# Layer 0 slot path: scheduling of the first one-hot selection tiles on the Vector engine around the slot/dense branch

A Trainium2 kernel in raw Bass, reviewed for correctness before it was run.

## The reference

~~~python
import numpy as np
import jax
import jax.numpy as jnp
def _softmax(x, axis=-1):
    return jax.nn.softmax(x, axis=axis)
def _gelu(x):
    return jax.nn.gelu(x, approximate=True)
def _silu(x):
    return jax.nn.silu(x)
def _sigmoid(x):
    return jax.nn.sigmoid(x)
def _layernorm(x, axis=-1, eps=1e-05):
    m = jnp.mean(x, axis=axis, keepdims=True)
    v = jnp.var(x, axis=axis, keepdims=True)
    return (x - m) / jnp.sqrt(v + eps)
def _scatter_add(tgt, idx, src, axis=0):
    return tgt.at[idx].add(src)
def _segment_sum(src, seg, n):
    return jax.ops.segment_sum(src, seg, n)
kernel_name = 'mk_adj_preln_d4_adj_r2_5a9217'
def setup_inputs(seed: int=0):
    np.random.seed(seed)
    _w = jnp.asarray
    def _rec_inputs():
        import jax
        import jax.numpy as jnp
        _gk = jax.random.key(seed)
        x = 0.0002141 + 1 * jax.random.normal(jax.random.fold_in(_gk, 1), (2048, 128), jnp.float32)
        _a = jax.random.bernoulli(jax.random.fold_in(_gk, 2), 0.000976562, (2048, 2048))
        _af = _a.astype(jnp.float32)
        adj = _af
        return (x, adj)
    x, adj = _rec_inputs()
    def _L0_gnn_setup():
        import jax, jax.numpy as jnp
        import numpy as np
        N = 3072
        IN_F = 128
        OUT_F = 128
        H = 4
        OUT_PER_HEAD = OUT_F // H
        ALPHA = 0.2
        NEG_BIG = -9000000000000000.0
        key = jax.random.key(seed)
        k1, k2, k3, k4 = jax.random.split(key, 4)
        h_mat = jax.random.normal(k1, (N, IN_F), dtype=jnp.float32)
        adj = (jax.random.uniform(k2, (N, N)) < 0.05).astype(jnp.float32)
        weight = jax.random.normal(k3, (IN_F, H * OUT_PER_HEAD), dtype=jnp.float32) * (1.0 / np.sqrt(IN_F))
        att_weight = jax.random.normal(k4, (H, 2 * OUT_PER_HEAD), dtype=jnp.float32) * (1.0 / np.sqrt(OUT_PER_HEAD))
        return {'h_mat': h_mat, 'adj': adj, 'weight': weight, 'att_weight': att_weight}
    _L0_gnn_all = _L0_gnn_setup()
    _L0_gnn_in = {k: v for k, v in _L0_gnn_all.items() if k in ('weight', 'att_weight')}
    del _L0_gnn_all
    def _L1_gnn_setup():
        import jax, jax.numpy as jnp
        import numpy as np
        N, E, D = (4096, 4096, 128)
        key = jax.random.key(seed)
        k1, k2 = jax.random.split(key)
        X = jax.random.normal(k1, (N, D), dtype=jnp.float32)
        H = jax.random.uniform(k2, (N, E), dtype=jnp.float32)
        return {'X': X, 'H': H}
    _L1_gnn_all = _L1_gnn_setup()
    _L1_gnn_in = {k: v for k, v in _L1_gnn_all.items() if k in ()}
    del _L1_gnn_all
    def _L2_gnn_setup():
        import jax, jax.numpy as jnp
        import numpy as np
        N, C_IN, C_OUT, K = (4096, 128, 128, 3)
        key = jax.random.key(seed)
        k1, k2, k3 = jax.random.split(key, 3)
        x = jax.random.normal(k1, (N, C_IN), dtype=jnp.float32)
        L = jax.random.normal(k2, (N, N), dtype=jnp.float32) / np.sqrt(N).astype(np.float32)
        W = jax.random.normal(k3, (K, C_OUT, C_IN), dtype=jnp.float32) / np.sqrt(C_IN).astype(np.float32)
        return {'x': x, 'L': L, 'W': W}
    _L2_gnn_all = _L2_gnn_setup()
    _L2_gnn_in = {k: v for k, v in _L2_gnn_all.items() if k in ('W',)}
    del _L2_gnn_all
    def _L3_gnn_setup():
        import jax, jax.numpy as jnp
        import numpy as np
        N_NODE = 2048
        N_FEA_IN = 128
        N_FEA_OUT = 128
        key = jax.random.key(seed)
        k_x, k_a, k_w, k_att = jax.random.split(key, 4)
        stdv_w = 1.0 / np.sqrt(N_FEA_OUT)
        stdv_a = 1.0 / np.sqrt(2 * N_FEA_OUT)
        X = jax.random.normal(k_x, (N_NODE, N_FEA_IN), dtype=jnp.float32)
        A = jax.random.uniform(k_a, (N_NODE, N_NODE), dtype=jnp.float32)
        W = jax.random.uniform(k_w, (N_FEA_IN, N_FEA_OUT), minval=-stdv_w, maxval=stdv_w, dtype=jnp.float32)
        a = jax.random.uniform(k_att, (1, 2 * N_FEA_OUT), minval=-stdv_a, maxval=stdv_a, dtype=jnp.float32)
        return {'X': X, 'A': A, 'W': W, 'a': a}
    _L3_gnn_all = _L3_gnn_setup()
    _L3_gnn_in = {k: v for k, v in _L3_gnn_all.items() if k in ('W', 'a')}
    del _L3_gnn_all
    return {'x': x, 'adj': adj, 'L0_gnn_weight': _L0_gnn_in['weight'], 'L0_gnn_att_weight': _L0_gnn_in['att_weight'], 'L2_gnn_W': _L2_gnn_in['W'], 'L3_gnn_W': _L3_gnn_in['W'], 'L3_gnn_a': _L3_gnn_in['a']}
def reference(x, adj, L0_gnn_weight, L0_gnn_att_weight, L2_gnn_W, L3_gnn_W, L3_gnn_a):
    import jax
    import jax.numpy as jnp
    def _L0_gnn_ref(h_mat, adj, weight, att_weight):
        import jax, jax.numpy as jnp
        import numpy as np
        N = 3072
        IN_F = 128
        OUT_F = 128
        H = 4
        OUT_PER_HEAD = OUT_F // H
        ALPHA = 0.2
        NEG_BIG = -9000000000000000.0
        n = h_mat.shape[0]
        wh = jnp.matmul(h_mat, weight).reshape(n, H, OUT_PER_HEAD)
        a_src = att_weight[:, :OUT_PER_HEAD]
        a_dst = att_weight[:, OUT_PER_HEAD:]
        logit_parent = jnp.einsum('nhf,hf->nh', wh, a_src)
        logit_child = jnp.einsum('nhf,hf->nh', wh, a_dst)
        e = jax.nn.leaky_relu(logit_parent[:, None, :] + logit_child[None, :, :], ALPHA)
        att = jnp.where(adj[..., None] > 0, e, NEG_BIG)
        att = jax.nn.softmax(att, axis=1)
        h_prime = jnp.einsum('njh,jhf->nhf', att, wh)
        return h_prime.reshape(n, -1)
    def _L1_gnn_ref(X, H):
        import jax, jax.numpy as jnp
        import numpy as np
        N, E, D = (4096, 4096, 128)
        msg = jnp.matmul(H.T, X)
        inv_deg = 1.0 / H.sum(axis=0)
        inv_deg = jnp.where(jnp.isinf(inv_deg), 0.0, inv_deg)
        return msg * inv_deg[:, None]
    def _L2_gnn_ref(x, L, W):
        import jax, jax.numpy as jnp
        import numpy as np
        N, C_IN, C_OUT, K = (4096, 128, 128, 3)
        k = W.shape[0]
        T0 = x
        T1 = L @ x
        out = T0 @ W[0].T
        if k > 1:
            out = out + T1 @ W[1].T
        for j in range(2, k):
            T2 = 2.0 * (L @ T1) - T0
            out = out + T2 @ W[j].T
            T0, T1 = (T1, T2)
        return out
    def _L3_gnn_ref(X, A, W, a):
        import jax, jax.numpy as jnp
        import numpy as np
        N_NODE = 2048
        N_FEA_IN = 128
        N_FEA_OUT = 128
        XW = jnp.matmul(X, W)
        f = W.shape[1]
        s_col = jnp.matmul(XW, a[0, :f])
        s_row = jnp.matmul(XW, a[0, f:])
        Z1 = jax.nn.leaky_relu(s_row[:, None] + s_col[None, :], negative_slope=0.01)
        den = jnp.exp(Z1)
        num = jnp.matmul(A, den)
        att = jnp.where(num != 0, den / jnp.where(num != 0, num, 1.0), 0.0)
        H = jnp.matmul(A, jnp.matmul(att, XW))
        return H
    h = jnp.maximum(_layernorm(x, axis=-1), 0.0)
    x = x + _L0_gnn_ref(h, adj, L0_gnn_weight, L0_gnn_att_weight)
    h = jnp.maximum(_layernorm(x, axis=-1), 0.0)
    x = x + _L1_gnn_ref(h, adj)
    h = jnp.maximum(_layernorm(x, axis=-1), 0.0)
    x = x + _L2_gnn_ref(h, adj, L2_gnn_W)
    h = jnp.maximum(_layernorm(x, axis=-1), 0.0)
    x = x + _L3_gnn_ref(h, adj, L3_gnn_W, L3_gnn_a)
    return x
_drawn_inputs = setup_inputs
def setup_inputs(seed=0):
    import zlib
    import numpy as np
    out = dict(_drawn_inputs(seed))
    spreads = {}
    factors = {'L0_gnn_att_weight': 3.122}
    for name, (base, spread) in spreads.items():
        noise = np.random.default_rng([zlib.crc32(name.encode()), seed]).standard_normal(out[name].shape)
        drawn = base * np.exp(spread * noise) if base else spread * noise
        out[name] = jnp.asarray(drawn.astype(out[name].dtype))
    for name, factor in factors.items():
        out[name] = (out[name] * factor).astype(out[name].dtype)
    return out
~~~

## The kernel before

This version passed the check below.

Parts that the change does not touch are left out, as marked.

~~~python
import math
import concourse.bass as bass
from concourse import mybir
from contextlib import ExitStack
F32 = mybir.dt.float32
F32R = mybir.dt.float32r
I32 = mybir.dt.int32
BF16 = mybir.dt.bfloat16
ALU = mybir.AluOpType
ACT = mybir.ActivationFunctionType
AX_X = mybir.AxisListType.X
P = 128
N = 2048
T = N // P
D = 128
H = 4
F = D // H
F1 = F + 1
HALF = N // 2
HT = T // 2
GT = 4
NG = T // GT
BANK = 512
PW = 3 * D + 2
PC = 3 * D + 1
WC = H * F1 + H
WP = D + 2 * H
PG = -(-T // 3)
CHUNKS = ((0, 5), (5, 10), (10, 16))
NC = len(CHUNKS)
EPS = 1e-5
TAYLOR = 11
HALVINGS = 3
TINY = 1.2e-38
KB = 1024
LOW = 1.25
def gnn_stack(nc, x, adj, w0, att0, w2, w3, a3, out):
    ctx = ExitStack()
    with ctx:
        def at(name, kb, shape, dt=F32):
            return nc.alloc_sbuf_tensor_at(name, shape, dt, offset=int((kb + LOW) * KB))
        def sem(name):
            return ctx.enter_context(nc.semaphore(name))
        A = at("A", 0, [P, T, N], BF16)
        ATr = at("ATr", 0, [P, T, HALF], F32R)
        AT = at("AT", 64, [P, T, N], BF16)
        X = at("X", 128, [P, T, D])
        WX = at("WX", 136, [P, T, WC])
        WH = WX[:, :, 0:H * F1].rearrange("p t (h f) -> p t h f", f=F1)
        B = 144.5
# ... lines 51 to 69 left out
        O = at("O", B + 57, [P, T, H, F1])
# ... lines 71 to 73 left out
        G = [at(f"G_{b}", B + 4 * b, [P, T, P], BF16) for b in range(2)]
# ... lines 75 to 110 left out
        XW = at("XW", 204, [P, T, D + 2])
        CR = XW[:, :, D:D + 2]
# ... lines 113 to 135 left out
        def const(name, shape, dt=F32):
# ... lines 137 to 139 left out
            size = -(-size * (2 if dt == BF16 else 4) // 32) * 32
            t = nc.alloc_sbuf_tensor_at(name, shape, dt, offset=int(top[0]))
            top[0] += size
            return t
# ... lines 144 to 175 left out
        wsum = const("wsum", [P, H, F1])
        cmax = nc.alloc_sbuf_tensor_at("cmax", [P, T, H], F32, offset=int(top[0]))
        xwc = [const(f"xwc_{b}", [P, D]) for b in range(2)]
        c3 = const("c3", [P, T])
# ... lines 180 to 183 left out
        bank = [ctx.enter_context(nc.psum_tensor(f"bank{i}", [P, BANK], F32)) for i in range(8)]
# ... lines 185 to 291 left out
        CREDIT = {uv_free: 2, p_free: 2, oT_ready: 4, o_turned: 2, o_kept: 2, at_copied[0]: 2, at_copied[1]: 2, mm_copied: 2,
# ... lines 293 to 314 left out
        def within(it, ahead):
            return not isinstance(it, int) or 0 <= it + ahead < T
        def rounds(engine, lead, follow):
            lead(0, 0)
# ... lines 319 to 328 left out
        def steps(engine, lead, follow, turn=None):
            lead(0, 0, 0)
            for half in range(2):
# ... lines 332 to 338 left out
                if half == 0:
                    if turn is not None:
                        turn()
                    lead(T, 0, 0)
# ... lines 343 to 362 left out
        def _(pool):
# ... lines 364 to 380 left out
            def diagonal(dst, col, n):
                if not isinstance(n, int) or n >= 2:
                    pool.wait_ge(bc_bank, n - 1)
                if not isinstance(n, int):
                    apart(pool)
                nc.gpsimd.tensor_tensor(dst[:, :].rearrange("p (t q) -> p t q", q=P),
# ... lines 387 to 433 left out
            def row_diagonals(it, b):
                pool.wait_ge(rows_bank, it + 1)
                if not isinstance(it, int):
                    apart(pool)
                nc.gpsimd.tensor_tensor(rows[b % 2][:, :, :], ident[:, :].unsqueeze(1).to_broadcast([P, H, P]),
# ... lines 439 to 469 left out
            def over_all3():
# ... lines 471 to 479 left out
                def z_step(jt, s=None):
                    for q in range(2):
                        if s is not None:
                            pool.wait_ge(lo_ready, 2 * s + q + 1)
                            if not isinstance(s, int):
                                apart(pool)
                        nc.gpsimd.tensor_tensor(zb[q][:, :, :],
# ... lines 487 to 489 left out
                def lo_step(s, jt, b):
                    for q in range(2):
                        pool.wait_ge(den_ready, 2 * s + q + 1)
                        qs = slice(HT * q, HT * q + HT)
                        nc.gpsimd.tensor_tensor(den_lo[b][:, qs, :], zb[q][:, :, :], den_hi[b][:, qs, :].bitcast(F32),
                                                ALU.subtract).then_inc(lo_ready, 1)
                    if isinstance(jt, int) and jt == T - 1:
                        if s == T - 1:
                            z_step(0, s)
# ... lines 499 to 524 left out
        def _(act):
# ... lines 526 to 593 left out
            def copy_output(it):
                act.wait_ge(pc_used, it + 5)
                if not isinstance(it, int):
                    apart(act)
                nc.scalar.copy(Oc[:, bass.ds(it, 1), :, :].rearrange("p o h f -> p (o h f)"),
                               bank[7][:, 0:H * F1]).then_inc(oc_copied, 1)
            def previous_output(it, b):
                if not isinstance(it, int) or it > 0:
                    copy_output(it - 1)
            def by_slots():
# ... lines 604 to 607 left out
            def products(dst, number, columns, turned=None, projected=None):
                for q in range(NG):
                    act.wait_ge(acc_used, NG * number + q + 1)
                    with act.Fori(0, GT // 2) as g:
                        for b in range(2):
                            act.wait_ge(mm_bank, T * number + GT * q + 2 * g + b + 1)
                            nc.scalar.copy(dst[q % 2][:, bass.ds(2 * g + b, 1), 0:columns].rearrange("p o n -> p (o n)"),
                                           bank[b][:, 0:columns]).then_inc(mm_copied, 1)
                    if turned is not None and q >= 1:
                        turned(q - 1)
                    if turned is not None and q >= 2:
                        projected(q - 2)
                if turned is not None:
                    projected(NG - 2)
                    turned(NG - 1)
# ... lines 623 to 626 left out
            def wide_products(dst, number, turned=None, projected=None):
                for t in (1, 3):
                    odd_tile(t, T * number + (0 if number != 2 else t - 3))
                for q in range(NG):
                    act.wait_ge(acc_used, NG * number + q + 1)
                    for k in range(GT):
# ... lines 633 to 635 left out
                        if k % 2 == 1 and t + 4 < T:
                            odd_tile(t + 4, T * number + t + 1)
                    if turned is not None and q >= 1:
                        turned(q - 1)
                    if turned is not None and q >= 2:
                        projected(q - 2)
                if turned is not None:
                    projected(NG - 2)
                    turned(NG - 1)
# ... lines 645 to 723 left out
            def keep3(it, b):
                act.wait_ge(att3_used, 4 * it + 12)
                if not isinstance(it, int):
                    apart(act)
                nc.scalar.activation(Un[:, bass.ds(it, 1), :].rearrange("p o f -> p (o f)"), bank[6 + b][:, 0:D], ACT.Copy,
# ... lines 729 to 746 left out
        def _(pe):
            def broadcast(dg, n, b):
                pe.wait_ge(diag_ready, n + 1)
                if not isinstance(n, int) or n >= 2:
                    pe.wait_ge(bc_copied, n - 1)
                nc.tensor.matmul(bank[4 + b][:, :], ones[:, :], dg[b][:, :], start=True, stop=True).then_inc(bc_bank, 1)
# ... lines 753 to 873 left out
            def prepare(it, b):
                if not isinstance(it, int) or it < T - 1:
                    broadcast_rows(it + 1, (b + 1) % 4)
                    gather(it + 1, (b + 1) % 4)
            def slot_output(it, b):
                pe.wait_ge(pc_ready, it + 5)
                pe.wait_ge(w_copied, it + 3)
                if not isinstance(it, int) or it > 0:
                    pe.wait_ge(oc_copied, it)
                for h in range(H):
# ... lines 884 to 894 left out
            def product(adjacency, pieces, number, columns, turn=None, project=None):
                pe.wait_ge(pieces_ready, NG * number + NG)
                for q in range(NG):
                    with pe.Fori(0, GT // 2) as g:
                        for b in range(2):
# ... lines 900 to 904 left out
                            last.then_inc(mm_bank, 1)
                    if turn is not None and q >= 1:
                        turn(q - 1)
                    if turn is not None and q >= 2:
                        project(q - 2)
                if turn is not None:
                    project(NG - 2)
                    turn(NG - 1)
                    project(NG - 1)
            def wide_product(pieces, number, turn=None, project=None):
                pe.wait_ge(pieces_ready, NG * number + NG)
                for q in range(NG):
                    for k in range(GT):
# ... lines 918 to 923 left out
                        last.then_inc(mm_bank, 1)
                    if turn is not None and q >= 1:
                        turn(q - 1)
                    if turn is not None and q >= 2:
                        project(q - 2)
                if turn is not None:
                    project(NG - 2)
                    turn(NG - 1)
# ... lines 932 to 975 left out
            def over_all3():
# ... lines 977 to 985 left out
                def num_step(s, jt, b):
                    pe.wait_ge(lo_ready, 2 * s + 2)
                    pe.wait_ge(num_free, 2 * s + 2)
                    for kt in range(T):
                        if isinstance(s, int) and s % T == 0:
                            pe.wait_ge(atr_ready, s + kt + 1)
                        for part, den in enumerate((den_hi, den_lo)):
# ... lines 993 to 1070 left out
        def _(dve):
# ... lines 1072 to 1139 left out
                then(nc.vector.tensor_tensor(mcol[:, :, :], cmax[:, :, :], tcol[:, :, :], ALU.max))
            def first_half(it):
                dve.wait_ge(at_bank[0], it + 1)
                nc.vector.tensor_copy(AT[:, 0:HT, P * it:P * it + P],
                                      bankb[2 * (it % 2)][:, :].rearrange("p (j i) -> p j i", j=HT)
                                      ).then_inc(at_copied[0], 1)
                dve.wait_ge(edge_bank, it + 1)
                nc.vector.tensor_scalar(some[:, it, :], bank[6 + it % 2][:, 0:T], 0.0, None,
                                        ALU.is_gt).then_inc(some_ready, 1)
            def projected0(g):
                dve.wait_ge(wh_bank, g + 1)
                n = min(3, T - 3 * g)
                ts = slice(3 * g, 3 * g + n)
                b = bank[4 + g % 2][:, 0:WP * n].rearrange("p (t c) -> p t c", c=WP)
                nc.vector.tensor_copy(WH[:, ts, :, 0:F], b[:, :, 0:D].rearrange("p t (h f) -> p t h f", h=H))
                nc.vector.tensor_copy(pcol[:, ts, :], b[:, :, D:D + H])
                nc.vector.tensor_copy(ccol[:, ts, :], b[:, :, D + H:WP]).then_inc(wh_ready, 1)
            dve.wait_ge(w_loaded, 80)
            for k in range(2):
                then(nc.vector.tensor_tensor(w0a[:, :, :], W0[:, 0:D].rearrange("p (h f) -> p h f", h=H),
                                             attB[:, :, F * k:F * k + F], ALU.mult))
                then(nc.vector.tensor_reduce(W0[:, D + H * k:D + H * k + H], w0a[:, :, :], AX_X, ALU.add))
            dve.sem_inc(w0_ready, 1)
            for k in range(2):
                then(nc.vector.tensor_tensor(a3B[:, k, :], a3B[:, k, :], W3[:, 0:D], ALU.mult))
                then(nc.vector.tensor_reduce(W3[:, D + k:D + k + 1], a3B[:, k, :], AX_X, ALU.add))
            nc.vector.tensor_copy(a3B[:, :, :], W3[:, D:D + 2].unsqueeze(2).to_broadcast([P, 2, D])).then_inc(w3_ready, 1)
            dve.wait_ge(x_loaded, 16)
            for q in range(NG):
                moments(q)
            for q in range(NG):
                normal(0, q, h0)
            first_half(0)
            dve.wait_ge(w2T_banks, 1)
            then(nc.vector.tensor_copy(W2[:, :, :].rearrange("p k o -> p (k o)"), bank[4][:, 0:3 * D]))
            nc.vector.tensor_tensor(W2[:, 0, :], W2[:, 0, :], W2[:, 2, :], ALU.subtract).then_inc(w2_ready, 1)
            first_half(1)
            for g in range(3):
                projected0(g)
            first_half(2)
            for g in range(3, PG):
                projected0(g)
            dve.wait_ge(wh_ready, PG)
            then(nc.vector.tensor_copy(c1col[:, :, :].rearrange("p h t -> p t h"), ccol[:, :, :]))
            dve.sem_inc(logits_ready, 1)
            then(nc.vector.tensor_reduce(ext[:, 0:H], c1col[:, :, :], AX_X, ALU.max))
            then(nc.vector.tensor_reduce(ext[:, H:2 * H], c1col[:, :, :], AX_X, ALU.min))
            nc.vector.tensor_scalar(ext[:, H:2 * H], ext[:, H:2 * H], -1.0, None, ALU.mult).then_inc(ext_ready, 1)
            first_half(3)
            first_half(4)
            dve.wait_ge(wsum_bank, 1)
            nc.vector.tensor_copy(wsum[:, :, :].rearrange("p h f -> p (h f)"), bank[4][:, 0:H * F1]).then_inc(wsum_ready, 1)
            dve.wait_ge(ext_bank, 1)
            then(nc.vector.tensor_reduce(exm[:, :], bank[5][0:2 * H, 0:P], AX_X, ALU.max))
            nc.vector.tensor_scalar(exd[:, :], ident[0:2 * H, 0:2 * H], exm[:, 0:1], None, ALU.mult).then_inc(ext_ready, 1)
            first_half(5)
            dve.wait_ge(ext_bank, 2)
            then(nc.vector.tensor_copy(ctop[:, :], bank[5][:, 0:H]))
            Cs = ctop[:, :].unsqueeze(1).to_broadcast([P, T, H])
            then(nc.vector.tensor_tensor(qcol[:, :, :], pcol[:, :, :], Cs, ALU.add))
            then(nc.vector.tensor_scalar(qcol[:, :, :], qcol[:, :, :], 0.0, None, ALU.max))
            then(nc.vector.tensor_tensor(WX[:, :, H * F1:WC], ccol[:, :, :], Cs, ALU.subtract))
            dve.sem_inc(guard_ready, 1)
            then(nc.vector.tensor_scalar(cmin[:, :], bank[5][:, H:2 * H], -1.0, None, ALU.mult))
            then(nc.vector.tensor_tensor(spread[:, 0:H], ctop[:, :], cmin[:, :], ALU.subtract))
            then(nc.vector.tensor_reduce(spread[:, H:H + 1], spread[:, 0:H], AX_X, ALU.max))
            then(nc.vector.tensor_scalar(spread[:, H:H + 1], spread[:, H:H + 1], 60.0, None, ALU.is_gt))
            for it in range(6, T):
                first_half(it)
            dve.wait_ge(rank_bank, 1)
            nc.vector.tensor_copy(iota[:, :], bank[5][:, 0:P]).then_inc(iota_ready, 1)
            dve.wait_ge(iota_ready, 1)
            dve.wait_ge(rank_bank, 2)
            then(nc.vector.tensor_tensor(slots[:, :, :], bank[4][:, 0:T * T].rearrange("p (i j) -> p i j", j=T),
                                         some[:, :, :], ALU.mult))
            then(nc.vector.tensor_reduce(over[:, :], slots[:, :, :].rearrange("p i j -> p (i j)"), AX_X, ALU.max))
            then(nc.vector.tensor_scalar(over[:, :], over[:, :], float(P - 1), None, ALU.is_gt))
            then(nc.vector.tensor_tensor(over[:, :], over[:, :], spread[:, H:H + 1], ALU.max))
            dve.sem_inc(over_ready, 1)
            nc.vector.tensor_copy(slotb[:, :, :], slots[:, :, :]).then_inc(choice, 1)
            dve.wait_ge(over_bank, 1)
            nc.vector.tensor_scalar(dense[:, :], bank[5][:, 0:1], 0.0, None, ALU.is_gt).then_inc(choice, 1)
            def finish(o):
                Ow, Osw = (t[:, :, :, :].rearrange("p t h f -> p t (h f)") for t in (o, Os))
                then(nc.vector.tensor_scalar(tcol[:, :, :].unsqueeze(3), o[:, :, :, F:F1], 0.0, None, ALU.is_equal))
                then(nc.vector.tensor_scalar(mk[:, :], tcol[:, :, 0:1].rearrange("p t o -> p (t o)"), 1.0, None,
                                             ALU.subtract))
                then(nc.vector.tensor_tensor(Os[:, :, :, :], tcol[:, :, :].unsqueeze(3).to_broadcast([P, T, H, F1]),
                                             wsum[:, :, :].unsqueeze(1).to_broadcast([P, T, H, F1]), ALU.mult))
                then(nc.vector.tensor_tensor(Ow, Ow, Osw, ALU.add))
                then(nc.vector.reciprocal(tcol[:, :, :].unsqueeze(3), o[:, :, :, F:F1]))
                then(nc.vector.tensor_tensor(o[:, :, :, 0:F], o[:, :, :, 0:F],
                                             tcol[:, :, :].unsqueeze(3).to_broadcast([P, T, H, F]), ALU.mult))
                X4 = X[:, :, :].rearrange("p t (h f) -> p t h f", h=H)
                then(nc.vector.tensor_tensor(X4, X4, o[:, :, :, 0:F], ALU.add))
            def over_all():
                dve.wait_ge(exp0_ready, 3)
                then(nc.vector.tensor_scalar(cmin[:, :], cmin[:, :], 1.0, None, ALU.subtract))
                for h in range(H):
                    dve.wait_ge(bc_copied, 4 * h + 4)
                    then(nc.vector.tensor_scalar(cB[h][:, :], cB[h][:, :], cmin[:, h:h + 1], None, ALU.subtract))
                for it in range(T):
                    for h in range(H):
                        then(nc.vector.tensor_tensor_reduce(out=junk[:, :], in0=A[:, it, :], in1=cB[h][:, :], scale=1.0,
                                                            scalar=0.0, op0=ALU.mult, op1=ALU.max,
                                                            accum_out=cmax[:, it, h:h + 1]))
                then(nc.vector.tensor_tensor(cmax[:, :, :], cmax[:, :, :],
                                             cmin[:, :].unsqueeze(1).to_broadcast([P, T, H]), ALU.add))
                leaky_sum(cmax[:, :, :])
                dve.wait_ge(pieces0_ready, 25)
                nc.vector.tensor_scalar(p2col[:, :, :].rearrange("p h t -> p t h"), pcol[:, :, :], 0.2, None,
                                        ALU.mult).then_inc(guard_ready, 1)
                nc.vector.tensor_tensor(pmcol[:, :, :].rearrange("p h t -> p t h"), pcol[:, :, :], mcol[:, :, :],
                                        ALU.subtract).then_inc(guard_ready, 1)
                nc.vector.tensor_scalar(c2col[:, :, :], c1col[:, :, :], 0.2, None, ALU.mult).then_inc(guard_ready, 1)
                dve.wait_ge(guard_ready, 4)
                nc.vector.tensor_tensor(p2col[:, :, :].rearrange("p h t -> p t h"),
                                        p2col[:, :, :].rearrange("p h t -> p t h"), mcol[:, :, :],
                                        ALU.subtract).then_inc(guard_ready, 1)
                for grp in range(2):
                    dve.wait_ge(at_copied[grp], T + 2)
                with dve.Fori(0, 2) as g:
                    for e in range(2):
                        for half in range(2):
                            u = 4 * g + 2 * e + half
                            for jt in range(T):
                                n = T * u + jt
                                b = jt % 2
                                dve.wait_ge(uv_ready, 2 * n + 2)
                                nc.vector.tensor_tensor(ub[b][:, :], ub[b][:, :], vb[b][:, :], ALU.max).then_inc(pmax, 1)
                                dve.wait_ge(pmax, n + 1)
                                dve.wait_ge(p_free, n + 1)
                                nc.vector.tensor_tensor(pb[b][:, :], ub[b][:, :], AT[:, jt, HALF * half:HALF * half + HALF],
                                                        ALU.min).then_inc(p_ready, 1)
                                dve.wait_ge(p_ready, n + 1)
                                dve.sem_inc(uv_free, 1)
                            dve.wait_ge(o_turned, u + 3)
                            nc.vector.tensor_copy(O[:, HT * half:HT * half + HT, bass.ds(2 * g + e, 1), :].rearrange("p t o f -> p t (o f)"),
                                                  bank[6 + half][:, 0:HT * F1].rearrange("p (t f) -> p t f", f=F1)
                                                  ).then_inc(o_kept, 1)
                dve.wait_ge(o_kept, 8 + 2)
                finish(O)
            def one_hot(it, b):
                dve.wait_ge(gathered, it + 1)
                if not isinstance(it, int):
                    apart(dve)
                nc.vector.tensor_tensor(G[b % 2][:, :, :], iota[:, :].unsqueeze(1).to_broadcast([P, T, P]),
                                        slotb[:, bass.ds(it, 1), :].rearrange("p o j -> p (o j)").unsqueeze(2)
                                        .to_broadcast([P, T, P]), ALU.is_equal).then_inc(g_ready, 1)
            def next_one_hot(it, b):
                if not isinstance(it, int) or it < T - 1:
                    one_hot(it + 1, (b + 1) % 4)
            def slot_weights(it, b):
                dve.wait_ge(w_copied, it + 3)
                dve.wait_ge(e_copied, it + 3)
                dve.wait_ge(rows_bank, it + 3)
                dve.wait_ge(pc_used, it + 1)
                for c in range(NC):
                    for h in range(H):
                        last = nc.vector.scalar_tensor_tensor(
                            zc[b][:, c, h, :], bank[4 + 2 * (b % 2)][:, P * h:P * h + P],
                            wc[b][:, c, H * F1 + h:H * F1 + h + 1], ATc[b % 2][:, c, :], ALU.max, ALU.mult)
                last.then_inc(pc_ready, 1)
            def by_slots():
                one_hot(0, 0)
                rounds(dve, next_one_hot, slot_weights)
                dve.wait_ge(oc_copied, T)
                finish(Oc)
            choose(dve, 0, *counted(by_slots, over_all))
            for q in range(NG):
                moments(q)
            then(nc.vector.memset(pcs[:, :, 3 * D:PW], 1.0))
            for q in range(NG):
                dve.wait_ge(rstd_ready, NG + q + 1)
                nc.vector.scalar_tensor_tensor(var[:, group(q)].unsqueeze(2), mv[:, group(q), 0:1], -1.0,
                                               rstd[:, group(q)].unsqueeze(2), ALU.mult, ALU.mult).then_inc(shift_ready, 1)
                dve.sem_inc(h_ready, 1)
            for q in range(NG):
                dve.wait_ge(h1_ready, q + 1)
                split(h1[:, group(q), :], pcs, q, rest)
            def layer1(q):
                dve.wait_ge(mm_copied, GT * q + GT + 2)
                gq = group(q)
                dg = accs[q % 2][:, :, 3 * D:PC].rearrange("p t o -> p (t o)")
                then(nc.vector.tensor_scalar(inv[:, gq], dg, 0.0, None, ALU.is_equal))
                then(nc.vector.tensor_tensor(deg[:, gq], dg, inv[:, gq], ALU.add))
                then(nc.vector.reciprocal(deg[:, gq], deg[:, gq]))
                then(nc.vector.tensor_scalar(inv[:, gq], dg, 0.0, None, ALU.not_equal))
                then(nc.vector.tensor_tensor(inv[:, gq], inv[:, gq], deg[:, gq], ALU.mult))
                join(accs, 0, q, sg)
                then(nc.vector.tensor_tensor(sg[:, :, :], sg[:, :, :], inv[:, gq].unsqueeze(2).to_broadcast([P, GT, D]),
                                             ALU.mult))
                then(nc.vector.tensor_tensor(X[:, gq, :], X[:, gq, :], sg[:, :, :], ALU.add))
                moments(q)
                normal_group(2, 1, q, h2)
            def first_pieces(q):
                dve.wait_ge(proj_ready, GT * q + GT)
                split_wide(ys[:, group(q), 2 * D:3 * D], pcs2, q)
            for q in range(NG):
                layer1(q)
                if q >= 2:
                    first_pieces(q - 2)
            for q in range(NG - 2, NG):
                first_pieces(q)
            for q in range(NG):
                dve.wait_ge(mm_copied, T + GT * q + GT + 2)
                join_wide(accs, q, sg)
                then(nc.vector.scalar_tensor_tensor(sg[:, :, :], sg[:, :, :], 2.0, ys[:, group(q), D:2 * D], ALU.mult,
                                                    ALU.add))
                split_wide(sg[:, :, :], pcs1, q)
            def layer2(q):
                dve.wait_ge(mm_copied, 2 * T + GT * q + GT + 2)
                join_wide(accs2, q, sg3)
                then(nc.vector.tensor_tensor(sg3[:, :, :], sg3[:, :, :], ys[:, group(q), 0:D], ALU.add))
                then(nc.vector.tensor_tensor(X[:, group(q), :], X[:, group(q), :], sg3[:, :, :], ALU.add))
                moments(q)
                normal_group(3, 2, q, h3)
            def one_hot3(it, b):
                dve.wait_ge(g3_used, it + 1)
                if not isinstance(it, int):
                    apart(dve)
                nc.vector.tensor_tensor(G3[b][:, :, :], iota[:, :].unsqueeze(1).to_broadcast([P, T, P]),
                                        slotb[:, bass.ds(it, 1), :].rearrange("p o j -> p (o j)").unsqueeze(2)
                                        .to_broadcast([P, T, P]), ALU.is_equal).then_inc(g3_ready, 1)
            one_hot3(0, 0)
            one_hot3(1, 1)
            nc.vector.memset(Eb[:, :, :], 0.0).then_inc(rp_ready, 1)
            nc.vector.tensor_copy(last3[:, :, 0:1], zeros[:, 0:NC].unsqueeze(2)).then_inc(rp_ready, 1)
            nc.vector.tensor_copy(last3[:, :, 1:2], ident[:, P - 1:P].to_broadcast([P, NC]).unsqueeze(2)).then_inc(rp_ready, 1)
            dve.wait_ge(rp_ready, 3)
            nc.vector.tensor_scalar(Eb[:, :, P - 1:P], mk[:, :].unsqueeze(2), 1.0, None, ALU.add).then_inc(rp_ready, 1)
            def scaled(q0, q1):
                dve.wait_ge(proj_ready, T + q1)
                ts = slice(GT * q0, GT * q1)
                part = 1.0 / (1 << HALVINGS)
                for k, f in enumerate((1.0, 0.01, -0.99)):
                    last = nc.vector.tensor_scalar(x3[:, ts, k:k + 1], XW[:, ts, D + 1:D + 2], f * part, None, ALU.mult)
                then(last)
            def exponentials(q0, q1):
                ts = slice(GT * q0, GT * q1)
                then(nc.vector.tensor_scalar(e3[:, ts, :], x3[:, ts, :], 1.0 / math.factorial(TAYLOR), None, ALU.mult))
                for n in range(TAYLOR - 1, 0, -1):
                    then(nc.vector.scalar_tensor_tensor(e3[:, ts, :], e3[:, ts, :], 1.0 / math.factorial(n), x3[:, ts, :],
                                                        ALU.add, ALU.mult))
                then(nc.vector.tensor_scalar(e3[:, ts, :], e3[:, ts, :], 1.0, None, ALU.add))
                for _ in range(HALVINGS):
                    then(nc.vector.tensor_tensor(e3[:, ts, :], e3[:, ts, :], e3[:, ts, :], ALU.mult))
                dve.sem_inc(exp3_ready, q1 - q0)
            for q in range(NG):
                layer2(q)
            scaled(0, NG - 1)
            exponentials(0, NG - 1)
            dve.wait_ge(proj_ready, T + NG)
            then(nc.vector.tensor_tensor(cr2[:, :, :], CR, CR, ALU.mult))
            then(nc.vector.tensor_reduce(over3[:, :], cr2[:, :, :].rearrange("p t k -> p (t k)"), AX_X, ALU.max))
            nc.vector.tensor_scalar(over3[:, :], over3[:, :], 100.0, over[:, 0:1], ALU.is_gt, ALU.max).then_inc(over_ready, 1)
            for col, k in ((c3, 0), (r3, 1)):
                nc.vector.tensor_copy(col[:, :].unsqueeze(2), CR[:, :, k:k + 1])
            nc.vector.tensor_scalar(c3s[:, :].unsqueeze(2), CR[:, :, 0:1], 0.01, None, ALU.mult).then_inc(logits_ready, 1)
            scaled(NG - 1, NG)
            dve.wait_ge(over_bank, 2)
            nc.vector.tensor_scalar(dense3[:, :], bank[7][:, 0:1], 0.0, None, ALU.is_gt).then_inc(choice, 1)
            exponentials(NG - 1, NG)
            nc.vector.tensor_tensor(um3[:, :].unsqueeze(2), ul3[:, :, 0:1], mk[:, :].unsqueeze(2), ALU.mult).then_inc(rp_ready, 1)
            nc.vector.tensor_copy(rp[:, :, :, 0], ul3[:, :, :]).then_inc(rp_ready, 1)
            dve.wait_ge(rp_ready, 6)
            nc.vector.tensor_tensor(rest2[:, :, :], ul3[:, :, :], rp[:, :, :, 0], ALU.subtract).then_inc(rp_ready, 1)
            dve.wait_ge(rp_ready, 7)
            nc.vector.tensor_copy(rp[:, :, :, 1], rest2[:, :, :]).then_inc(rp_ready, 1)
            dve.wait_ge(rp_ready, 8)
            nc.vector.tensor_tensor(rest2[:, :, :], rest2[:, :, :], rp[:, :, :, 1], ALU.subtract).then_inc(rp_ready, 1)
            dve.wait_ge(rp_ready, 9)
            nc.vector.tensor_copy(rp[:, :, :, 2], rest2[:, :, :]).then_inc(rp_ready, 1)
            def over_all3():
                def narrow(half, tiles):
                    for kt in tiles:
                        nc.vector.tensor_copy(ATr[:, kt, :], AT[:, kt, HALF * half:HALF * half + HALF]).then_inc(atr_ready, 1)
                narrow(0, range(T))
                def leaky_step(s, jt, b):
                    for q in range(2):
                        dve.wait_ge(z_ready, 2 * s + q + 1)
                        nc.vector.scalar_tensor_tensor(zb[q][:, :, :], zb[q][:, :, :], 0.01, zb[q][:, :, :], ALU.mult,
                                                       ALU.max).then_inc(leaky_ready, 1)
                def rec_step(s, jt, b, half):
                    dve.wait_ge(att_free, s + 2)
                    for c in range(2):
                        dve.wait_ge(num_bank, 2 * s + c + 5)
                        nc.vector.tensor_scalar(mx[c][:, :], bank[2 * b + c][:, :], TINY, None, ALU.max).then_inc(rec_seq, 1)
                        dve.wait_ge(dT_ready, 2 * s + c + 1)
                        nc.vector.tensor_tensor(dT[c][:, :], dT[c][:, :], dv[c][:, :], ALU.max).then_inc(dmax, 1)
                        dve.wait_ge(dmax, 2 * s + c + 1)
                        nc.vector.scalar_tensor_tensor(dT[c][:, :], bank[2 * b + c][:, :], 0.0, dT[c][:, :],
                                                       ALU.not_equal, ALU.mult).then_inc(num_free, 1)
                        dve.wait_ge(rec_seq, 2 * s + c + 1)
                        dve.wait_ge(num_free, 2 * s + c + 5)
                        nc.vector.reciprocal(mx[c][:, :], mx[c][:, :]).then_inc(rec_ready, 1)
                def second_half():
                    dve.wait_ge(num_bank, 2 * T + 4)
                    narrow(1, range(T))
                steps(dve, leaky_step, rec_step, second_half)
                dve.wait_ge(un_ready, 4)
                for q in range(NG - 1):
                    split_wide(Un[:, group(q), :], pcs3, q)
            def edges3(it, b):
                dve.wait_ge(g3_used, it + 3)
                dve.wait_ge(at3_ready, it + 3)
                pieces = bank[4 + b][:, NC * P:NC * P + 6 * NC].rearrange("p (c w k) -> p c w k", w=2, k=3)
                ul = rc[b][:, :, :].unsqueeze(3)
                if within(it, -2):
                    dve.wait_ge(denc_ready, 3 * it - 3)
                nc.vector.tensor_tensor(ul, last3[:, :, :].unsqueeze(3), pieces[:, :, :, 2:3], ALU.add).then_inc(rc_seq, 1)
                dve.wait_ge(rc_seq, 3 * it + 1)
                nc.vector.tensor_tensor(ul, ul, pieces[:, :, :, 1:2], ALU.add).then_inc(rc_seq, 1)
                dve.wait_ge(rc_seq, 3 * it + 2)
                nc.vector.tensor_tensor(ul, ul, pieces[:, :, :, 0:1], ALU.add).then_inc(rc_seq, 1)
                dve.wait_ge(rc_seq, 3 * it + 3)
                dve.sem_inc(e3_copied, 1)
            def den3(it, b, c):
                dve.wait_ge(rc_seq, 3 * it + 3)
# ... lines 1459 to 1461 left out
            def own3(it, b):
                if within(it, -2):
                    dve.wait_ge(att3_ready, 4 * it + 4)
                if not isinstance(it, int):
                    apart(dve)
                nc.vector.tensor_tensor(dTc[b][:, :, :],
# ... lines 1468 to 1481 left out
            def tile3(it, b):
                if within(it, 2):
                    one_hot3(it + 2, b)
                for c in range(4):
# ... lines 1486 to 1493 left out
                    if c == 2 and within(it, 2):
                        edges3(it + 2, b)
                    if not within(it, 1) and c < NG - 1:
                        if c == 0:
                            dve.wait_ge(un3_kept, GT * (NG - 1) + 2)
# ... lines 1499 to 1519 left out
_INS = ["x", "adj", "L0_gnn_weight", "L0_gnn_att_weight", "L2_gnn_W", "L3_gnn_W", "L3_gnn_a"]
def kernel(**inputs):
# ... lines 1522 to 1527 left out
    for name in _INS:
        a = np.ascontiguousarray(inputs[name])
        arrays[f"in_{name}"] = a
        args.append(nc.dram_tensor(f"in_{name}", a.shape, mb.dt.from_np(a.dtype), kind="ExternalInput").ap())
    args.append(nc.dram_tensor("out_0", (N, D), mb.dt.float32, kind="ExternalOutput").ap())
# ... lines 1533 to 1536 left out
~~~

## The change

The slot path of layer 0 builds one-hot selection matrices `G` from `iota` and `slotb`, and PE then uses them to gather. The change builds the first two on the Vector engine before `choose(dve, 0, ...)`, so that their cost overlaps with the branch decision and PE finds both `G` buffers ready when it enters `by_slots`. `next_one_hot` skips its call for trip 0, because tile 1 is already built. The total number of one-hots on the slot path stays at T.

~~~diff
--- before.py
+++ after.py
@@ -1286,9 +1286,9 @@
                 nc.vector.tensor_tensor(G[b % 2][:, :, :], iota[:, :].unsqueeze(1).to_broadcast([P, T, P]),
                                         slotb[:, bass.ds(it, 1), :].rearrange("p o j -> p (o j)").unsqueeze(2)
                                         .to_broadcast([P, T, P]), ALU.is_equal).then_inc(g_ready, 1)
             def next_one_hot(it, b):
-                if not isinstance(it, int) or it < T - 1:
+                if not isinstance(it, int) or 0 < it < T - 1:
                     one_hot(it + 1, (b + 1) % 4)
             def slot_weights(it, b):
                 dve.wait_ge(w_copied, it + 3)
                 dve.wait_ge(e_copied, it + 3)
@@ -1300,12 +1300,13 @@
                             zc[b][:, c, h, :], bank[4 + 2 * (b % 2)][:, P * h:P * h + P],
                             wc[b][:, c, H * F1 + h:H * F1 + h + 1], ATc[b % 2][:, c, :], ALU.max, ALU.mult)
                 last.then_inc(pc_ready, 1)
             def by_slots():
-                one_hot(0, 0)
                 rounds(dve, next_one_hot, slot_weights)
                 dve.wait_ge(oc_copied, T)
                 finish(Oc)
+            one_hot(0, 0)
+            one_hot(1, 1)
             choose(dve, 0, *counted(by_slots, over_all))
             for q in range(NG):
                 moments(q)
             then(nc.vector.memset(pcs[:, :, 3 * D:PW], 1.0))
~~~

## The check

The check is the build for the chip, then a run in the instruction-level simulator with its race detector on. The run must end, and the outputs must be finite and agree with the reference within bounds. The ways it can end:

A. it passes
B. a data race: two accesses to the same memory (SBUF, PSUM or DRAM) that nothing orders, a PSUM bank conflict among them
C. a semaphore race: a wait that different increments can meet, or an increment or clear that is not ordered with a wait and can change what the wait sees
D. deadlock or hang: instructions wait on each other for ever, whether the build finds the cycle, the simulator stops, or the run times out
E. NaN or inf turns up in an output or on the way
F. wrong values: finite, but they differ from the reference by more than the check allows
G. a read of memory that was never written or still holds another tile's data, or an access out of bounds
H. the build refuses the kernel: no space, an operand or instruction that the hardware rules do not allow, or a check of the builder such as low-precision accumulation
I. the chip stops the program with an error

## The review, before the run

**Trip counts.** Before, `by_slots` issued `one_hot(0, 0)`, and `rounds` called `lead(0, 0)`, which issued `one_hot(1, 1)`. Later leads issued 2 to 15. Now 0 and 1 are issued ahead of the branch, `0 < it < T - 1` drops only the integer call with `it == 0`, and later leads still issue 2 to 15. That makes 16 increments of `g_ready` in the same order, with the same buffers (`b % 2` = 0, 1). Safe on the slot path.

**Waits of the moved calls.** `dve.wait_ge(gathered, it + 1)` asks for 1 and 2 before PE has gathered anything. The two `G` buffers fit a starting credit of 2. The old code also reached `one_hot(1, 1)` before its first `slot_weights`. The credit line is partly hidden, but the counts agree, so a hang is unlikely.

**Which branch runs.** The adjacency has about 256 edges per row tile, or about 240 distinct columns. The widest chunk (6 tiles, 768 columns) holds about 90 of them, below the limit of 127. The slot path should be taken. In `over_all`, other engines could write whatever shares the `G` region (B to B + 8 KB) while the DVE fills it. That hazard depends on hidden layout and on a branch these inputs should not take. `by_slots` itself now raises `g_ready` 14 times.

**`G` against earlier users of its bytes.** The old one-hots ran directly after `choose`. Its wait, as far as the visible increments show, is on `choice`, which only the DVE raises here. Ordering against other engines' earlier reads is therefore about the same as before.

**`iota`.** It is written with `.then_inc(iota_ready, 1)` and followed by `dve.wait_ge(iota_ready, 1)`. Safe.

**`slotb`: the place that deserves the least trust.** The order on the DVE is now:

1. `dve.sem_inc(over_ready, 1)`
2. `nc.vector.tensor_copy(slotb[:, :, :], slots[:, :, :]).then_inc(choice, 1)`
3. `dve.wait_ge(over_bank, 1)`
4. the `dense` op, `.then_inc(choice, 1)`
5. `one_hot(0, 0)`, which reads `slotb[:, bass.ds(it, 1), :]`

The completion of the `slotb` write is signalled only through `choice`. Before the change, `choose` stood between writer and reader. It must wait for both `choice` increments before it reads `dense`, and that wait also covered `slotb`. Both moved one-hots now stand ahead of it.

The remaining waits do not help:
- `over_bank` comes from PE work released by `over_ready`, which is raised before the `slotb` copy is issued. PE can finish while that copy is in flight.
- `gathered >= 1` and `gathered >= 2` are met by credit.
- No wait on `choice` stands before the read.

Program order on the DVE does not close this. The Trainium skill's page "VectorE: DVE Perf Modes" says that the drain between DVE ops does not make a same-engine read-after-write safe. It does report that one intervening op removed the stale read in measurement, and `dense` is such an op. That is an observation on silicon, not an ordering edge for a detector.

The kernel itself waits even across intervening ops. `Eb` is written by a memset, two copies follow, and `dve.wait_ge(rp_ready, 3)` still precedes its update. `p2col` is rewritten three ops later behind `dve.wait_ge(guard_ready, 4)`. `mx` has `rec_seq` between its writer and `reciprocal` with two ops between. The same care is missing for `slotb`.

A wait for the first `choice` increment before `one_hot(0, 0)` would restore the edge.

**Shapes, dtypes, numerics.** The instruction is unchanged, so the build should accept it. Simulated values would probably be right if the run went on; the likely report is the unordered write and read of `slotb`.

Chances: A 0.13, B 0.77, C 0.02, D 0.02, E 0.005, F 0.02, G 0.02, H 0.01, I 0.005.
Forecast: B.

## The result

The version failed with a data race.

~~~text
RaceCondition: Single-core race (core 0)
READ(slotb_190) without proper synchronization with prior op WRITE(slotb_190) which is DVE instruction #138, but this READ is only synchronized with DVE instructions through #137.
Prior Instruction I-8945 : DVE TensorCopy out=[dt.bfloat16@slotb_190_set:[[256, 128], [1, 256]]] in=[dt.float32@slots_90_set:[[256, 128], [1, 256]]]  update:S[choice]++1
Current Instruction I-8949 : DVE TensorTensor wait:S[gathered]>=1 out=[dt.bfloat16@G_0_91_set:[[2048, 128], [1, 2048]]] in=[dt.bfloat16@iota_191_set:[[128, 128], [0, 16], [1, 128]], dt.bfloat16@slotb_190_set:[[256, 128], [1, 16], [0, 128]]] op=AluOpType.is_equal  update:S[g_ready]++1
~~~

## The repair

A later version passed the same check. Against the failing version:

~~~diff
--- before.py
+++ after.py
@@ -1298,18 +1298,19 @@
                     for h in range(H):
                         last = nc.vector.scalar_tensor_tensor(
                             zc[b][:, c, h, :], bank[4 + 2 * (b % 2)][:, P * h:P * h + P],
                             wc[b][:, c, H * F1 + h:H * F1 + h + 1], ATc[b % 2][:, c, :], ALU.max, ALU.mult)
                 last.then_inc(pc_ready, 1)
             def by_slots():
                 rounds(dve, next_one_hot, slot_weights)
                 dve.wait_ge(oc_copied, T)
                 finish(Oc)
+            dve.wait_ge(choice, 1)
             one_hot(0, 0)
             one_hot(1, 1)
             choose(dve, 0, *counted(by_slots, over_all))
             for q in range(NG):
                 moments(q)
             then(nc.vector.memset(pcs[:, :, 3 * D:PW], 1.0))
             for q in range(NG):
                 dve.wait_ge(rstd_ready, NG + q + 1)
                 nc.vector.scalar_tensor_tensor(var[:, group(q)].unsqueeze(2), mv[:, group(q), 0:1], -1.0,
~~~

## Why

The fault lies in the two lines now placed ahead of the branch, `one_hot(0, 0)` and `one_hot(1, 1)`. Each reads `slotb[:, bass.ds(it, 1), :]`. The array is written shortly before by `nc.vector.tensor_copy(slotb[:, :, :], slots[:, :, :]).then_inc(choice, 1)`. The copy signals its completion by its increment of `choice`.

The order on the Vector engine in the failing version is:

1. `dve.sem_inc(over_ready, 1)`
2. the copy into `slotb`, which raises `choice` when complete
3. `dve.wait_ge(over_bank, 1)`
4. the `dense` comparison, which raises `choice` again
5. `one_hot(0, 0)`, whose own wait is `dve.wait_ge(gathered, it + 1)`, that is `gathered >= 1`
6. `one_hot(1, 1)`
7. `choose(dve, 0, ...)`

None of the waits between the write and the read depends on the write. The PE work that raises `over_bank` is left out. If it is released by `over_ready`, which fits the tool message, the wait proves nothing on the Vector engine later than `over_ready`, and `over_ready` is raised before the copy is issued. The wait on `gathered` concerns the reuse of the `G` buffers. Nothing in steps 3 to 5 waits on `choice`.

The tool message agrees with this. The prior instruction is the `TensorCopy` into `slotb` with `update:S[choice]++1`. The current one is the `TensorTensor` into `G_0` with `wait:S[gathered]>=1`. The write is DVE instruction #138, and the read is ordered only after DVE instructions through #137. Ordering therefore stops one instruction short of the copy, which fits a last proven point just before it. Which source line is #137 is not stated.

Before the change the same read stood inside `by_slots`, behind `choose`. That version passed, so if its run took the slot path, some wait there covered the write. The body of `choose` is left out. The natural reading is that it waits for the two `choice` increments before it uses `dense`. Moving the calls forward kept the instruction and its trip counts but left this inherited wait behind them.

The repair is one added line, `dve.wait_ge(choice, 1)`, before `one_hot(0, 0)`. Among the lines shown, the `slotb` copy is the first to raise `choice`, and `dense` is the second. Both increments come from the Vector engine, whose queue is strictly first in, first out, so the first to arrive should be the copy's, and the checker accepted the wait as ordering the read after the copy. `one_hot(1, 1)` follows on the same engine and is covered by the same wait.

This is a cure, not a silencing of the checker. It adds the missing edge from the writer's completion to the reader, and it removes neither an access nor a check. It asks for 1 and not 2, so it need not wait for `dense` to finish, and the two one-hots still run ahead of the branch.

The change to `next_one_hot`, `0 < it < T - 1`, has nothing to do with the fault. It drops only the integer call for trip 0. The repaired version keeps that line and passes, so the `gathered` waits of the two moved calls held in that run, and the shift in trips held too if the run took the slot path. The other lines in the repair's diff are context.

The evidence does not settle two things. It does not show which branch the checked run took, so the safety of filling `G` ahead of `over_all` is not shown by it. Nor does it show what values the failing version would have produced, because the run stopped at the race (not run).

## On a chip

The Trainium skill's page "VectorE: DVE Perf Modes" says that program order and the drain do not make a same-engine read-after-write safe, but also that one intervening DVE op removed the stale reads it measured. Here the `dense` op and a wait on `over_bank` stand between, so a stale `slotb` is unlikely by that measurement but not excluded by any ordering. No chip run of this kernel is shown.

## The review in hindsight

The forecast was right in letter, buffer and pair of instructions. The deciding step was to list the Vector engine's instructions in order after the move and test each remaining wait against the `slotb` write. It judged, with the PE code left out, that `over_bank` is released by `over_ready`, "which is raised before the `slotb` copy is issued", and that `gathered` is met by credit. The tool's "through #137" fits that result.

The review also resisted two easy ways to close the suspicion. It did not accept program order on one engine, and it did not accept the intervening `dense` op as an edge. It backed this from the kernel itself, which waits on `rp_ready`, `guard_ready` and `rec_seq` even where other ops stand between a write and the next access to the same array.

Its statement that `choose` "must wait for both `choice` increments" could not be checked, since that body is left out, but the forecast did not depend on it. No visible wait between the copy and the read is on `choice`; that the hidden PE work behind `over_bank` and the hidden credit of `gathered` add no edge was an inference, and the tool message bears it out. The fix it named, a wait for the first `choice` increment before `one_hot(0, 0)`, is the line that the repair adds.

## What to carry to other kernels

When an instruction is moved ahead of a branch, helper or wait, list each operand it reads and find the wait that now proves the writer complete; a wait that the old position supplied does not move with it. Check that this wait covers the writer itself, because a semaphore round trip through another engine that was released before the write was issued proves nothing about it. Program order on the Vector engine does not count as that proof, even with another op in between.
